# A change to a kernel

A Trainium2 kernel in raw Bass. Each change is traced through the code before it is run; then its result is given, and at the end why.

## The inputs

From the reference program:

~~~python
kernel_name = 'mk_lm_tower_d1_tok_ids768_r4_4eda05'
~~~

The reference program's inputs, by name, type and shape:

~~~text
x: int32 [32, 128]
mask_BS_i1_0: int32 [32, 128]
L0_tok_tok_w: float32 [30522, 192]
L0_tok_pos_w: float32 [128, 192]
L0_tok_type_w: float32 [2, 192]
L0_tok_gamma: float32 [192]
L0_tok_beta: float32 [192]
L0_attn_in_proj_w: float32 [16, 768, 192]
L0_attn_conv_w: float32 [16, 384, 1, 4]
L0_attn_conv_b: float32 [16, 384]
L0_attn_x_proj_w: float32 [16, 80, 384]
L0_attn_dt_proj_w: float32 [16, 384, 48]
L0_attn_dt_proj_b: float32 [16, 384]
L0_attn_A_log: float32 [16, 384, 16]
L0_attn_D: float32 [16, 384]
L0_attn_out_proj_w: float32 [16, 192, 384]
L0_attn_norm_w: float32 [16, 192]
L0_attn_final_norm_w: float32 [192]
L0_ffn_P: float32 [8, 192, 16]
L0_ffn_C: float32 [8, 64, 16]
L0_ffn_W1: float32 [8, 64, 16, 32]
L0_ffn_b1: float32 [8, 64, 32]
L0_ffn_W2: float32 [8, 64, 32, 16]
L0_ffn_b2: float32 [8, 64, 16]
L0_ffn_G1: float32 [128, 64]
L0_ffn_g1b: float32 [64]
L0_ffn_G2: float32 [64, 192]
L0_ffn_g2b: float32 [192]
~~~

## The kernel

This version passes the check below. Parts that the changes do not touch are left out, as marked.

~~~python
from contextlib import ExitStack
import concourse.bass as bass
from concourse import mybir
F32 = mybir.dt.float32
BF16 = mybir.dt.bfloat16
I32 = mybir.dt.int32
ALU = mybir.AluOpType
ACT = mybir.ActivationFunctionType
AX = mybir.AxisListType
NB, S, H = 32, 128, 192
TOK = NB * S
KT, KP = 2, 96
NL, IN, NST, R, KC = 16, 384, 16, 48, 4
IB = IN // 128
CH = 512
CB = CH // S
NCH = TOK // CH
STEPS = NL * NCH
# ... lines 19 to 21 left out
SP, RR, ME, HD, GH = 8, 16, 64, 32, 64
TOPK = 4
TILES = CH // 128
EB = 4
NBLK = ME // EB
class Step:
    def __init__(self, it, s):
        self.it, self.s = it, s
# ... lines 30 to 38 left out
    def tokens(self):
        return bass.ds((self.number() % NCH) * CH, CH)
# ... lines 41 to 45 left out
def lm_tower(nc, ids, type_ids, tok_w, pos_w, type_w, gamma, beta, w_in, w_front, w_dt, w_back, a_log,
             final_w, p_w, c_blocks, w1, b1, w2, b2, g1, g1b, g2, g2b, h_scratch, out, steps=STEPS):
    ctx = ExitStack()
    with ctx:
# ... lines 50 to 53 left out
        def sem(name):
            return ctx.enter_context(nc.semaphore(name))
        x_all = sb("x_all", [KP, KT, TOK])
        c_bc = sb("c_bc", [128, NST, CH])
        u_buf = sb("u_buf", [128, 2, IB, CH])
        z_buf = sb("z_buf", [128, 2, IB, CH])
        ndt = sb("ndt", [128, 2, IB, CH])
        dtu = sb("dtu", [128, 2, IB, CH])
        decay = sb("decay", [128, 3, 2, CB, S])
        state = sb("state", [128, 3, 2, CH])
        state_c = sb("state_c", [128, 3, 2, CH])
        exp_t = sb("exp_t", [128, IB, CH])
        rel_t = sb("rel_t", [128, IB, CH])
        xn = sb("xn", [KP, KT, CH])
        rs = sb("rs", [KP, CH])
        dtr = sb("dtr", [R, CH])
        bc3 = sb("bc3", [96, 2, CH], BF16)
        bc_mid = sb("bc_mid", [96, CH], BF16)
        bc_rest = sb("bc_rest", [96, CH])
        y_rows = sb("y_rows", [128, CH])
        gated = sb("gated", [128, IB, CH])
        sel = sb("sel", [96, 2 * NST, 128], BF16)
        ident = sb("ident", [128, 128])
        nident = sb("nident", [128, 128])
        win_x = sb("win", [128, KT * 2 * IN + KT])
        win = win_x[0:KP, :]
# ... lines 80 to 87 left out
        small = sb("small", [128, 6 * NB])
# ... lines 89 to 97 left out
        b_bank = pb("b_bank", [128, 2, 2, CH])
        y_bank = pb("y_bank", [128, CH])
        c_bank = pb("c_bank", [128, CH])
        f_bank = pb("f_bank", [128, CH])
        k_bank = pb("k_bank", [128, CH])
# ... lines 103 to 162 left out
        mw_in = sem("mw_in")
# ... lines 164 to 177 left out
        xft_ready = sem("xft_ready")
        zt_full = sem("zt_full")
        zt_ready = sem("zt_ready")
        sc_full = sem("sc_full")
        dif_ready = sem("dif_ready")
        exs_ready = sem("exs_ready")
        wt_ready = sem("wt_ready")
        wt_full = sem("wt_full")
        wt_kept = sem("wt_kept")
        whi_ready = sem("whi_ready")
# ... lines 188 to 193 stand in the diff
        hg_ready = sem("hg_ready")
        hg_used = sem("hg_used")
        comb_ready = sem("comb_ready")
        g1_full = sem("g1_full")
        g1_ready = sem("g1_ready")
        o_full = sem("o_full")
        o_ready = sem("o_ready")
        mchain = sem("mchain")
        out_done = sem("out_done")
        stored = sem("stored")
        PROD_BANKS = (k_bank, f_bank, k_bank, f_bank, c_bank, f_bank, k_bank, c_bank, f_bank, k_bank,
                      f_bank, k_bank, f_bank)
# ... lines 206 to 212 left out
        def steps_loop(eng, step):
            step(Step(0, 0), first=True)
            step(Step(0, 1))
            if steps > 4:
                with eng.Fori(1, steps // 2 - 1) as it:
                    step(Step(it, 0))
                    step(Step(it, 1))
            step(Step(0, steps - 2), norm=False)
            step(Step(0, steps - 1), norm=False, front=False)
# ... lines 222 to 225 left out
        typ2 = z_buf[:, :, :, :].rearrange("p a i t -> p (a i t)")
        typ_g = [(typ, typ2)[g // 2][:, (g % 2) * GB * H:(g % 2 + 1) * GB * H].rearrange(
            "p (b h) -> p b h", b=GB) for g in range(GR)]
        sq_g = ndt[:, :, :, :].rearrange("p a i t -> p (a i t)")[:, 0:GB * H].rearrange("p (b h) -> p b h", b=GB)
        x0_g = [dtu[:, :, :, :].rearrange("p a i t -> p (a i t)")[:, g * GB * H:(g + 1) * GB * H].rearrange(
            "p (b h) -> p b h", b=GB) for g in range(2)]
        vecs = exp_t[:, :, :].rearrange("p a b -> p (a b)")
        pos_v, gam_v, bet_v = (vecs[:, i * H:(i + 1) * H] for i in range(3))
        id_v = y_rows[:, 0:2 * NB].bitcast(I32)
# ... lines 235 to 248 stand in the diff
        b2_v = uf[:, 2944:3072].rearrange("p (s m) -> p s m", m=2 * RR)
        g1_v, g1b_v = wfr[:, 0:GH], wfr[0:GH, GH:GH + 1]
        fw_v, g2_v = wbk[:, 0:H], wbk[0:GH + 1, H:2 * H]
        def tiles(v):
            return v.rearrange("p (t h) -> p t h", t=TILES)
        h_in, h2, xf, sqm = (tiles(zf[:, i * TILES * H:(i + 1) * TILES * H]) for i in range(4))
# ... lines 255 to 265 stand in the diff
        top4 = small[:, 96:160].rearrange("p (s k) -> p s k", s=SP)
        den, rden = small[:, 160:168], small[:, 168:176]
        xt_p = b_bank[:, 0, :, 0:2 * H].rearrange("p a (b h) -> p a b h", b=2)
        xft_p = b_bank[0:KP, 1, :, :]
        sc_p = (f_bank, k_bank)
        h1_p, gate_p = (b_bank[:, i, :, :] for i in range(2))
        LOW = -3.0e38
        @block.sync
        def _(sp):
            sp.dma_start(id_v[:, 0:NB], ids).then_inc(ids_in, 16)
            sp.dma_start(id_v[:, NB:2 * NB], type_ids).then_inc(ids_in, 16)
            sp.dma_start(pos_v, pos_w).then_inc(vec_in, 16)
            sp.dma_start(gam_v, gamma.partition_broadcast(128)).then_inc(vec_in, 16)
            sp.dma_start(bet_v, beta.partition_broadcast(128)).then_inc(vec_in, 16)
            def load_layer(layer):
                first = layer * NCH
                later = not isinstance(first, int) or first > 0
                if later:
                    sp.wait_ge(z_ready, first * IB)
                sp.dma_start(win[:, :], w_in[bass.ds(layer, 1)].rearrange("a p m -> (a p) m")).then_inc(ww_in, 16)
                if later:
                    sp.wait_ge(rel_ready, first * IB)
                sp.dma_start(wfr[:, :], w_front[bass.ds(layer, 1)].rearrange("a p m -> (a p) m")).then_inc(wf_in, 16)
                sp.dma_start(wdt[:, :], w_dt[bass.ds(layer, 1)].rearrange("a p m -> (a p) m")).then_inc(wf_in, 16)
                if later:
                    sp.wait_ge(ea_ready, first)
                sp.dma_start(alog[:, :], a_log[bass.ds(layer, 1)].rearrange("a p m -> (a p) m")).then_inc(wa_in, 16)
                if later:
                    sp.wait_ge(x_ready, first * KT)
                sp.dma_start(wbk[:, :], w_back[bass.ds(layer, 1)].rearrange("a p m -> (a p) m")).then_inc(wb_in, 16)
            nl = (steps + NCH - 1) // NCH
            load_layer(0)
            for g in range(GR):
                sp.wait_ge(h_ready, g + 1)
                sp.dma_start(h_scratch[:, g * GB:(g + 1) * GB, :], emb[:, g * GB:(g + 1) * GB, :]).then_inc(h_stored, 16)
            if nl > 1:
                with sp.Fori(1, nl) as layer:
# ... lines 303 to 315 stand in the diff
                sp.sem_inc(stored, 1)
        @block.gpsimd
        def _(pool):
            pool.memset(ident[:, :], 0.0).then_inc(pool_chain, 1)
            pool.memset(nident[:, :], 0.0).then_inc(pool_chain, 1)
            pool.memset(sel[:, :, :], 0.0).then_inc(pool_chain, 1)
            pool.memset(half[:, :], 0.5).then_inc(pool_chain, 1)
            pool.memset(epst[:, :], EPS).then_inc(consts, 1)
            pool.memset(onesm[:, :], 1.0).then_inc(consts, 1)
            pool.memset(decay[:, :, :, :, 0:1], 0.0).then_inc(consts, 1)
            pool.wait_ge(pool_chain, 4)
            for m, fill in ((ident, 1.0), (nident, -1.0)):
# ... lines 328 to 331 left out
            for part in range(3):
                pool.wait_ge(consts, 6 + part)
                pool.affine_select(out=sel[32 * part:32 * part + 32, :, :], in_=sel[32 * part:32 * part + 32, :, :],
# ... lines 335 to 345 left out
            def scale_x(fi):
                pool.wait_ge(rs_ready, fi.count(1, 1))
                pool.wait_ge(xr_ready, fi.count(1, 1))
                pool.tensor_tensor(xn[:, :, :], xn[:, :, :], rs[:, :].unsqueeze(1).to_broadcast([KP, KT, CH]), ALU.mult
                                   ).then_inc(xn_ready, 1)
            def times_c(g, j):
# ... lines 352 to 356 left out
                pool.tensor_tensor(state_c[:, j % 3, :, :], state[:, j % 3, :, :], c_bc[:, 2 * q:2 * q + 2, :],
                                   ALU.mult).then_inc(cm_done, 1)
            def gate_z(g, i):
# ... lines 360 to 362 left out
                pool.tensor_tensor(gated[:, i, :], gated[:, i, :], z_buf[:, g.parity, i, :], ALU.mult
                                   ).then_inc(gz_ready, 1)
            def step(g, first=False, front=True, norm=True):
                for j in range(SLOTS):
                    times_c(g, j)
                    if j == 5 and not first:
# ... lines 369 to 376 left out
            gate_z(Step(0, steps - 1), 2)
        @block.scalar
        def _(act):
            act.wait_ge(consts, 9)
            for g in range(GR):
# ... lines 382 to 390 left out
                for t in range(GB // CB):
                    for k in range(KT):
# ... lines 393 to 395 left out
                        act.activation(x_all[:, k, c * CH:(c + 1) * CH], (f_bank, k_bank)[k][0:KP, :], ACT.Copy
# ... lines 397 to 401 left out
            def ln_square(fi):
                act.wait_ge(norm_full, fi.count(1, 1))
                need(act, xn_ready, fi.count(1, 0))
                act.activation(rs[:, :], f_bank[0:KP, :], ACT.Ln, bias=epst[0:KP, 0:1], scale=1.0 / H
# ... lines 406 to 410 left out
            def weigh_x(fi):
                for k in range(KT):
                    ins = act.activation(xn[:, k, :], x_all[:, k, fi.tokens()], ACT.Copy, scale=nw_v[:, k:k + 1])
# ... lines 414 to 429 left out
            def take_x_proj(fi):
                act.wait_ge(f_full, fi.count(FUSES, XP + 1))
                act.activation(dtr[:, :], PROD_BANKS[XP][0:R, :], ACT.Copy, scale=0.5).then_inc(hi_ready, 1)
                act.activation(bc3[64:96, fi.parity, :], PROD_BANKS[XP][64:96, :], ACT.Copy, scale=half[64:96, 0:1]
                               ).then_inc(hi_ready, 1)
            def middle(fi):
                act.wait_ge(rest_ready, fi.count(1, 1))
                act.activation(bc_mid[64:96, :], bc_rest[64:96, :], ACT.Copy).then_inc(mid_ready, 1)
                act.wait_ge(mid_ready, fi.count(1, 1))
                act.activation(bc3[32:64, fi.parity, :], bc_mid[64:96, :], ACT.Copy).then_inc(parts_ready, 1)
            def abs_relu(fi, m):
# ... lines 441 to 444 left out
                act.activation(rel_t[:, m, :], x, ACT.Relu, bias=dt_b[:, m:m + 1]).then_inc(rel_ready, 1)
# ... lines 446 to 451 left out
            def take_ndt(fi, m):
                act.wait_ge(soft_full, fi.count(IB, m + 1))
                act.activation(ndt[:, fi.parity, m, :], PROD_BANKS[SOFT + m][:, :], ACT.Copy, scale=-1.0
# ... lines 455 to 471 left out
            def keep_c(g, n):
# ... lines 473 to 475 left out
                act.activation(c_bc[:, n, :], c_bank[:, :], ACT.Copy).then_inc(c_kept, 1)
            def keep_y(g, i):
                act.wait_ge(turned, g.count(SLOTS, PAIRS * (i + 1)))
                need(act, k_full, g.count(KUSES, i - (2 if i == 0 else 0)))
                act.activation(y_rows[:, :], y_bank[:, :], ACT.Copy, scale=2.0).then_inc(y_kept, 1)
            def step(g, first=False, front=True, norm=True):
                f, h = g.plus(1), g.plus(2)
                for j in range(SLOTS):
# ... lines 484 to 499 left out
                    if j == 2 and not first:
# ... lines 501 to 553 left out
            soft_ln(p)
            inverse_rms(p.plus(1))
            weigh_x(p.plus(1))
            take_a(p)
            take_ndt(p, 0)
            take_ndt(p, 1)
            act.wait_ge(h_stored, 16 * GR)
            for n in range(2 * C_EARLY - 1):
                keep_c(p, n)
            decays(p, 0)
# ... lines 564 to 569 stand in the diff
                act.wait_ge(xt_full, c + 1)
                act.activation(sqm.rearrange("p (a b) h -> p a b h", a=2), xt_p, ACT.Square).then_inc(xsq_ready, 1)
                act.wait_ge(xss_ready, c + 1)
                act.activation(sm_ln, sm_ss, ACT.Ln, bias=epst[:, 0:1], scale=1.0 / H).then_inc(xln_ready, 1)
                act.wait_ge(xln_ready, c + 1)
                act.activation(sm_rs, sm_ln, ACT.Exp, scale=-0.5).then_inc(xrs_ready, 1)
                act.wait_ge(hc_ready, c + 1)
                act.activation(sqm, xf, ACT.Square).then_inc(hsq_ready, 1)
                act.wait_ge(hvar_ready, c + 1)
                act.activation(sm_vln, sm_var, ACT.Ln, bias=epst[:, 0:1], scale=1.0 / H).then_inc(hln_ready, 1)
                act.wait_ge(hln_ready, c + 1)
                act.activation(sm_rstd, sm_vln, ACT.Exp, scale=-0.5).then_inc(hrs_ready, 1)
                act.wait_ge(xft_full, c + 1)
# ... lines 583 to 588 stand in the diff
                    act.wait_ge(wt_full, c * TILES + (t + 1))
                    act.activation(wt32[:, :, t * 128:(t + 1) * 128],
                                   c_bank[:, :].rearrange("p (s t) -> p s t", s=4), ACT.Copy).then_inc(wt_kept, 1)
                act.wait_ge(wt_kept, c * TILES + TILES)
                act.activation(w_parts[0], wt32, ACT.Copy).then_inc(whi_ready, 1)
                act.wait_ge(wrest_ready, c + 1)
                act.activation(w_parts[1], wrest, ACT.Copy).then_inc(wmid_ready, 1)
                for b in range(SP * NBLK):
                    act.wait_ge(h1_full, c * (SP * NBLK) + (b + 1))
                    if b >= 3:
# ... lines 599 to 604 stand in the diff
                act.activation(g1o[0:GH, :], f_bank[0:GH, :], ACT.Gelu_apprx_tanh, bias=g1b_v).then_inc(g1_ready, 1)
        @block.vector
        def _(dve):
            chain = [0]
            def link(ins):
                chain[0] += 1
                ins.then_inc(dve_chain, 1)
                dve.wait_ge(dve_chain, chain[0])
            def layer_norm(src, dst, k):
                link(dve.tensor_reduce(st_sum, src, AX.X, ALU.add))
                link(dve.tensor_scalar(st_mean, st_sum, 1.0 / H, None, ALU.mult))
                dve.tensor_tensor(dst, src, st_mean.unsqueeze(2).to_broadcast([128, GB, H]), ALU.subtract
                                  ).then_inc(centred, 1)
                dve.wait_ge(squared, k + 1)
                dve.tensor_reduce(st_var, sq_g, AX.X, ALU.add).then_inc(var_ready, 1)
                dve.wait_ge(rstd_ready, k + 1)
                return dve.tensor_tensor(dst, dst, st_rstd.unsqueeze(2).to_broadcast([128, GB, H]), ALU.mult)
            dve.wait_ge(vec_in, 48)
            for g in range(GR):
                e = emb[:, g * GB:(g + 1) * GB, :]
                dve.wait_ge(tok_rows[g], 32 * GB)
                link(dve.tensor_tensor(e, e, pos_v.unsqueeze(1).to_broadcast([128, GB, H]), ALU.add))
                link(dve.tensor_tensor(e, e, typ_g[g], ALU.add))
                link(layer_norm(e, e, 2 * g))
                link(dve.tensor_tensor(e, e, gam_v.unsqueeze(1).to_broadcast([128, GB, H]), ALU.mult))
                link2 = dve.tensor_tensor(e, e, bet_v.unsqueeze(1).to_broadcast([128, GB, H]), ALU.add)
# ... lines 631 to 635 left out
            def tap(fi, m, k):
# ... lines 637 to 642 left out
                ins = dve.scalar_tensor_tensor(out=u[:, :, k:S], in0=f[:, :, 0:S - k],
                                               scalar=conv_w[:, m, KC - 1 - k:KC - k], in1=u[:, :, k:S],
                                               op0=ALU.mult, op1=ALU.add)
                ins.then_inc(tap_done, 1)
            def silu_u(fi, m):
                dve.wait_ge(thu_ready, fi.count(IB, m + 1))
                u = u_buf[:, fi.parity, m, :]
                dve.scalar_tensor_tensor(out=u, in0=exp_t[:, m, :], scalar=1.0, in1=u, op0=ALU.add, op1=ALU.mult
                                         ).then_inc(u_ready, 1)
            def silu_z(fi, m):
                dve.wait_ge(thz_ready, fi.count(IB, m + 1))
                z = z_buf[:, fi.parity, m, :]
                dve.scalar_tensor_tensor(out=z, in0=z, scalar=1.0, in1=PROD_BANKS[IB + m][:, :], op0=ALU.add, op1=ALU.mult
                                         ).then_inc(z_ready, 1)
            def rest(fi):
                dve.wait_ge(hi_ready, fi.count(2, 2))
                dve.scalar_tensor_tensor(out=bc_rest[64:96, :], in0=PROD_BANKS[XP][64:96, :], scalar=half[64:96, 0:1],
                                         in1=bc3[64:96, fi.parity, :], op0=ALU.mult, op1=ALU.subtract
# ... lines 661 to 665 left out
            def one_less(fi, m):
                dve.wait_ge(exp_ready, fi.count(1, 1))
                dve.tensor_scalar(dtu[:, fi.parity, m, :], exp_t[:, m, :], 1.0, -1.0, ALU.add, ALU.add
                                  ).then_inc(w1_ready, 1)
            def take_dtu(fi, m):
                dve.wait_ge(ndt_ready, fi.count(IB, m + 1))
                dve.tensor_tensor(dtu[:, fi.parity, m, :], u_buf[:, fi.parity, m, :], PROD_BANKS[SOFT + m][:, :], ALU.mult
                                  ).then_inc(dtu_ready, 1)
            def drive(g, j):
# ... lines 675 to 678 left out
                b = b_bank[:, j % 2, :, :]
                dve.tensor_tensor(b, dtu[:, g.parity, i, :].unsqueeze(1).to_broadcast([128, 2, CH]), b, ALU.mult
                                  ).then_inc(drive_ready, 1)
            def scan(g, j):
# ... lines 683 to 685 left out
                dve.tensor_tensor_scan(state[:, j % 3, :, :].rearrange("p a t -> p (a t)"),
                                       decay[:, j % 3, :, :, :].rearrange("p a b t -> p (a b t)"),
                                       b_bank[:, j % 2, :, :].rearrange("p a t -> p (a t)"),
                                       0.0, ALU.mult, ALU.add).then_inc(scan_done, 1)
            def gate_d(g, i):
# ... lines 691 to 693 left out
                dve.scalar_tensor_tensor(out=gated[:, i, :], in0=u_buf[:, g.parity, i, :], scalar=d_v[:, i:i + 1],
                                         in1=BACK_BANKS[i][:, :], op0=ALU.mult, op1=ALU.add).then_inc(g_ready, 1)
            def residual(g, k):
                dve.wait_ge(k_full, g.count(KUSES, IB + 1 + k))
                x = x_all[:, k, g.tokens()]
                dve.scalar_tensor_tensor(out=x, in0=BACK_BANKS[IB + k][0:KP, :], scalar=0.25, in1=x,
                                         op0=ALU.mult, op1=ALU.add).then_inc(x_ready, 1)
            def step(g, first=False, front=True, norm=True):
                f = g.plus(1)
                for j in range(SLOTS):
# ... lines 704 to 743 left out
                    if not first:
# ... lines 745 to 754 left out
                silu_z(p, m)
            rest(p)
            lowest(p)
            for m in range(IB):
                one_less(p, m)
            take_dtu(p, 0)
            steps_loop(dve, step)
            last = Step(0, steps - 1)
            gate_d(last, 2)
# ... lines 764 to 782 stand in the diff
                    at[0] += 1
                    ins.then_inc(mchain, 1)
                    dve.wait_ge(mchain, c * ML + (MC + at[0]))
                dve.wait_ge(xsq_ready, c + 1)
                dve.tensor_reduce(sm_ss, sqm, AX.X, ALU.add).then_inc(xss_ready, 1)
                dve.wait_ge(xrs_ready, c + 1)
                mlink(dve.tensor_tensor(h2.rearrange("p (a b) h -> p a b h", a=2), xt_p,
                                        sm_rs.rearrange("p (a b) -> p a b", a=2).unsqueeze(3).to_broadcast([128, 2, 2, H]),
                                        ALU.mult))
                mlink(dve.tensor_tensor(h2, h2, fw_v.unsqueeze(1).to_broadcast([128, TILES, H]), ALU.mult))
                dve.wait_ge(h_back, c * 16 + 16)
                mlink(dve.tensor_tensor(h2, h2, h_in, ALU.add))
                mlink(dve.tensor_reduce(sm_sum, h2, AX.X, ALU.add))
                mlink(dve.tensor_scalar(sm_mean, sm_sum, 1.0 / H, None, ALU.mult))
                dve.tensor_tensor(xf, h2, bc(sm_mean), ALU.subtract).then_inc(hc_ready, 1)
                dve.wait_ge(hsq_ready, c + 1)
# ... lines 799 to 804 stand in the diff
                    dve.wait_ge(sc_full, c * TILES + (t + 1))
                    apart()
                    for s in range(SP):
                        ins = dve.max(top8[:, s, :], p3[:, s, :])
                    mlink(ins)
                    mlink(dve.tensor_copy(top4[:, :, 0:TOPK], top8[:, :, 0:TOPK]))
                    apart()
                    for s in range(SP):
                        ins = dve.match_replace(rep[:, s * ME:(s + 1) * ME], top4[:, s, :], p3[:, s, :], LOW)
                    dve.tensor_tensor(dif.rearrange("p (s m) -> p s m", s=SP), p3,
                                      top8[:, :, 0:1].to_broadcast([128, SP, ME]), ALU.subtract).then_inc(dif_ready, 1)
                    mlink(ins)
                    mlink(dve.tensor_tensor(rep, p, rep, ALU.not_equal))
                    dve.wait_ge(exs_ready, c * TILES + (t + 1))
                    mlink(dve.tensor_tensor(exs, exs, rep, ALU.mult))
                    mlink(dve.tensor_reduce(den, exs.rearrange("p (s m) -> p s m", s=SP), AX.X, ALU.add))
                    mlink(dve.reciprocal(rden, den))
                    dve.tensor_tensor(wt.rearrange("p (s m) -> p s m", s=SP), exs.rearrange("p (s m) -> p s m", s=SP),
                                      rden.unsqueeze(2).to_broadcast([128, SP, ME]), ALU.mult).then_inc(wt_ready, 1)
                dve.wait_ge(whi_ready, c + 1)
                dve.tensor_tensor(wrest, wt32, w_parts[0], ALU.subtract).then_inc(wrest_ready, 1)
                dve.wait_ge(wmid_ready, c + 1)
                dve.tensor_tensor(w_parts[2], wrest, w_parts[1], ALU.subtract).then_inc(wlo_ready, 1)
                for b in range(SP * NBLK):
                    dve.wait_ge(gelu_done, c * (SP * NBLK) + (b + 1))
                    dve.wait_ge(gate_full, c * (SP * NBLK) + (b + 1))
                    if b >= 3:
# ... lines 832 to 837 stand in the diff
                dve.wait_ge(o_ready, c + 1)
                dve.sem_inc(mix_open, 1)
                assert at[0] == ML
        @block.tensor
        def _(pe):
            pe.wait_ge(consts, 9)
            for g in range(GR):
                pe.wait_ge(x0_ready, g + 1)
                for t in range(GB // CB):
                    for k in range(KT):
                        need(pe, x0_kept, (g * (GB // CB) + t) * KT + k - 1)
                        for b in range(CB):
                            ins = pe.transpose((f_bank, k_bank)[k][0:KP, b * S:(b + 1) * S],
                                               x0_g[g % 2][:, t * CB + b, k * KP:(k + 1) * KP], ident[:, :])
                        ins.then_inc(x0_turned, 1)
            def start_product(fi, use, first=False):
                b = fi.plus(-2)
                if use == 0 and not first:
                    pe.wait_ge(dtu_ready, fi.count(IB, -1))
                elif use == 1:
                    if first:
# ... lines 859 to 863 left out
                elif use == 4 and not first:
# ... lines 865 to 868 left out
                elif use == XP:
                    if first:
# ... lines 871 to 879 left out
                elif use == SOFT + 1:
                    if first:
# ... lines 882 to 887 left out
            def norm_sum(fi, first=False):
                pe.wait_ge(sq_ready, fi.count(1, 1))
                if first:
# ... lines 891 to 893 left out
                for k in range(KT):
                    ins = pe.matmul(f_bank[0:KP, :], onesm[:, :], xn[:, k, :], start=(k == 0), stop=(k == KT - 1))
                ins.then_inc(norm_full, 1)
            def in_proj(fi, m, first=False):
                if m == 0:
                    pe.wait_ge(xn_ready, fi.count(1, 1))
                bank = start_product(fi, m, first)
# ... lines 901 to 904 left out
            def x_proj(fi, first=False):
                pe.wait_ge(u_ready, fi.count(IB, IB))
                bank = start_product(fi, XP, first)
# ... lines 908 to 917 left out
            def softplus_first(fi, m, ln_read, first=False):
# ... lines 919 to 922 left out
                bank = start_product(fi, SOFT + m, first)
                pe.matmul(bank[:, :], ident[:, :], exp_t[:, m, :], start=True, stop=False)
                pe.matmul(bank[:, :], ident[:, :], rel_t[:, m, :], start=False, stop=False)
            def softplus_second(fi, m):
# ... lines 927 to 930 left out
                pe.matmul(bank[:, :], ident[:, :], ndt[:, fi.parity, m, :], start=False, stop=False)
                pe.matmul(bank[:, :], nident[:, :], dtu[:, fi.parity, m, :], start=False, stop=True
                          ).then_inc(soft_full, 1)
            def spread_b(g, j):
# ... lines 935 to 938 left out
                for k in range(2):
                    n = 2 * (j % PAIRS) + k
                    ins = pe.matmul(b_bank[:, j % 2, k, :], sel[:, n, :], bc3[:, g.parity, :], start=True, stop=True)
                ins.then_inc(b_full, 1)
            def spread_c(g, n):
# ... lines 944 to 948 left out
                pe.matmul(c_bank[:, :], sel[:, NST + n, :], bc3[:, g.parity, :], start=True, stop=True
                          ).then_inc(c_full, 1)
            def sum_states(g, j):
# ... lines 952 to 955 left out
                for k in range(2):
                    for t in range(TILES):
                        ins = pe.matmul(y_bank[:, t * 128:(t + 1) * 128], state_c[:, j % 3, k, t * 128:(t + 1) * 128],
                                        ident[:, :], start=(q == 0 and k == 0 and t == 0),
                                        stop=(q == PAIRS - 1 and k == 1), is_transpose=True, skip_group_check=True)
                ins.then_inc(turned, 1)
            def y_back(g, i, front=True, final=False):
# ... lines 963 to 974 left out
                for t in range(TILES):
                    ins = pe.transpose(BACK_BANKS[i][:, t * 128:(t + 1) * 128], y_rows[:, t * 128:(t + 1) * 128],
                                       ident[:, :])
                ins.then_inc(k_full, 1)
            def out_proj(g, m):
# ... lines 980 to 982 left out
                for k in range(IB):
                    ins = pe.matmul(BACK_BANKS[IB + m][0:KP, :], w_out_v[:, k, m * KP:(m + 1) * KP], gated[:, k, :],
                                    start=(k == 0), stop=(k == IB - 1))
                ins.then_inc(k_full, 1)
            def step(g, first=False, front=True, norm=True):
                f, h = g.plus(1), g.plus(2)
                b = g.plus(-1)
                for j in range(SLOTS):
# ... lines 991 to 996 left out
                    elif not first:
# ... lines 998 to 1006 left out
                    if j == 4 and not first:
# ... lines 1008 to 1010 left out
                    if j in (7, 8) and not first:
# ... lines 1012 to 1041 left out
            for m in range(2):
                softplus_first(p, m, True, True)
                softplus_second(p, m)
            for n in range(2 * C_EARLY):
                spread_c(p, n)
            spread_b(p, 0)
            steps_loop(pe, step)
            last = Step(0, steps - 1)
            for j in range(SLOTS - 3, SLOTS):
                sum_states(last, j)
# ... lines 1052 to 1058 stand in the diff
                for t in range(TILES):
                    for k in range(KT):
                        ins = pe.transpose(xt_p[:, t // 2, t % 2, k * KP:(k + 1) * KP], xs[:, k, t * 128:(t + 1) * 128],
                                           ident[0:KP, 0:KP])
                ins.then_inc(xt_full, 1)
                pe.wait_ge(xf_ready, c + 1)
                for k in range(KT):
                    for t in range(TILES):
                        ins = pe.transpose(xft_p[:, k, t * 128:(t + 1) * 128], xf[:, t, k * KP:(k + 1) * KP], ident[:, :])
                ins.then_inc(xft_full, 1)
                pe.wait_ge(xft_ready, c + 1)
                for k in range(KT):
# ... lines 1071 to 1076 stand in the diff
                            pe.wait_ge(wt_ready, c * TILES + (t - 1))
                        pe.matmul(sc_p[t % 2][:, :], z_t[:, t * 128:(t + 1) * 128], cb_v, start=True, stop=True
                                  ).then_inc(sc_full, 1)
                    if t >= 1:
                        pe.wait_ge(wt_ready, c * TILES + t)
                        if t >= 2:
                            pe.wait_ge(wt_kept, c * TILES + (t - 1))
                        for sp in range(4):
                            ins = pe.transpose(c_bank[:, sp * 128:(sp + 1) * 128], wt[:, sp * 128:(sp + 1) * 128],
                                               ident[:, :])
                        ins.then_inc(wt_full, 1)
                pe.wait_ge(wt_kept, c * TILES + TILES)
                pe.wait_ge(wlo_ready, c + 1)
# ... lines 1090 to 1107 stand in the diff
                        sp, r = s // 2, 32 * (s // 2)
                        pe.wait_ge(hg_ready, c * (SP * NBLK) + (d + 1))
# ... lines 1110 to 1116 stand in the diff
                pe.wait_ge(g1_ready, c + 1)
                for t in range(TILES):
                    ins = pe.matmul(xt_p[:, t // 2, t % 2, :], g1o[0:GH + 1, t * 128:(t + 1) * 128], g2_v,
                                    start=(t % 2 == 0), stop=True, skip_group_check=True)
                ins.then_inc(o_full, 1)
_INS = ['ids', 'type_ids', 'tok_w', 'pos_w', 'type_w', 'gamma', 'beta', 'w_in', 'w_front', 'w_dt', 'w_back', 'a_log',
        'final_w', 'p_w', 'c_blocks', 'w1', 'b1', 'w2', 'b2', 'g1', 'g1b', 'g2', 'g2b']
def lay_out(inputs):
    import numpy as np
    a = {k: np.asarray(v) for k, v in inputs.items()}
    m = {k[8:]: v for k, v in a.items() if k.startswith("L0_attn_")}
    f = {k[7:]: v for k, v in a.items() if k.startswith("L0_ffn_")}
    cat = np.concatenate
    def blocks(v):
        v = v.reshape(NL, IB, 128, -1)
        return v.transpose(0, 2, 1, 3).reshape(NL, 128, -1)
    x_proj = np.zeros((NL, 96, IN), np.float32)
    x_proj[:, :R] = m["x_proj_w"][:, :R]
    x_proj[:, 64:] = m["x_proj_w"][:, R:]
    in_t = m["in_proj_w"].transpose(0, 2, 1).reshape(NL, KT, KP, 2 * IN).transpose(0, 2, 1, 3).reshape(NL, KP, -1)
    w_in = cat([in_t, m["norm_w"].reshape(NL, KT, KP).transpose(0, 2, 1)], 2)
    w_front = cat([blocks(x_proj.transpose(0, 2, 1)), blocks(m["conv_w"]), blocks(m["conv_b"]),
# ... lines 1139 to 1150 stand in the diff
        "ids": a["x"].T, "type_ids": a["mask_BS_i1_0"].T,
        "tok_w": a["L0_tok_tok_w"], "pos_w": a["L0_tok_pos_w"], "type_w": a["L0_tok_type_w"],
        "gamma": a["L0_tok_gamma"], "beta": a["L0_tok_beta"],
        "w_in": w_in, "w_front": w_front, "w_dt": m["dt_proj_w"].transpose(0, 2, 1), "w_back": w_back,
# ... lines 1155 to 1161 stand in the diff
        "g1": f["G1"], "g1b": f["g1b"].reshape(GH, 1),
        "g2": f["G2"], "g2b": f["g2b"],
    }
def kernel(**inputs):
    import numpy as np
    import concourse.bacc as bacc
    from concourse.bass_utils import run_bass_kernel_spmd
    nc = bacc.Bacc("TRN2", target_bir_lowering=False, num_devices=1)
    laid = lay_out(inputs)
    arrays, args = {}, []
    for name in _INS:
        v = np.ascontiguousarray(laid[name])
        arrays[f"in_{name}_dram"] = v
        args.append(nc.dram_tensor(f"in_{name}_dram", v.shape, mybir.dt.from_np(v.dtype), kind="ExternalInput").ap())
    h_scratch = nc.dram_tensor("h_scratch", (S, NB, H), F32, kind="Internal").ap()
    out = nc.dram_tensor("out_dram", (NB, S, H), F32, kind="ExternalOutput").ap()
    lm_tower(nc, *args, h_scratch, out)
    r = run_bass_kernel_spmd(nc, [arrays], core_ids=[0])
    return r.results[0]["out_dram"]
~~~

## The check

Each version is built for the chip and then run in the instruction-level simulator with its race detector on. The run must end, and the outputs must be finite and agree with the reference within bounds. A version can fail by a data race, a semaphore race, a deadlock, NaN or inf, wrong values, a read of memory that it has not written, or a refusal by the build. The simulator fills memory that was never written with NaN and refuses most reads of bytes that still belong to an earlier tile. The race detector takes semaphore waits and drains, with what follows from them, as order. Queue order serves between TensorE's matmuls and transposes, except in the row-tile case below; on another engine it does not order a compute instruction's write after an earlier compute instruction's read, whatever the distance. It also counts as data races, when nothing orders them, two engines on one PSUM bank and 32-partition quadrant, reads included; two matmuls from different row tiles of one tiling mode into one bank and quadrant; and two Pool instructions in which different Q7 cores both read or both write the same 16 partitions, the cores being counted from each operand's start partition. A wait on an engine's compute instruction covers its earlier compute instructions. Most reads of SBUF or PSUM bytes last written under another tensor's name are refused, padding included.

## Change 1, to the kernel above

~~~diff
--- before.py
+++ after.py
@@ -188,6 +188,17 @@
         wrest_ready = sem("wrest_ready")
         wmid_ready = sem("wmid_ready")
         wlo_ready = sem("wlo_ready")
+        g_in = [sem(f"g_in{i}") for i in range(2)]
+        w1_full = sem("w1_full")
+        w1_hi_ready = sem("w1_hi_ready")
+        w1_rest_ready = sem("w1_rest_ready")
+        w1_mid_ready = sem("w1_mid_ready")
+        w1_built = sem("w1_built")
+        zs_full = sem("zs_full")
+        zhi_ready = sem("zhi_ready")
+        zrest_ready = sem("zrest_ready")
+        zmid_ready = sem("zmid_ready")
+        z_built = sem("z_built")
         h1_full = sem("h1_full")
         gelu_done = sem("gelu_done")
         gate_full = sem("gate_full")
@@ -235,14 +246,26 @@
         st_sum, st_mean, st_var, st_ln, st_rstd = (small[:, i * GB:(i + 1) * GB] for i in range(5))
         def flat(t):
             return t.rearrange("p a i t -> p (a i t)")
+        def exp_flat(t):
+            return t[:, :, :].rearrange("p i t -> p (i t)")
         uf, zf, nf, df = (flat(t[:, :, :, :]) for t in (u_buf, z_buf, ndt, dtu))
         sf, scf = flat(state[:, :, :, :]), flat(state_c[:, :, :, :])
         dcf = decay[:, :, :, :, :].rearrange("p r a b t -> p (r a b t)")
         cf = c_bc[:, :, :].rearrange("p a b -> p (a b)")
-        NW1 = 2 * ME * HD
-        w1_v = cf[:, 0:NW1]
-        w2_v = cf[:, NW1:2 * NW1].rearrange("p (b m) -> p b m", m=2 * RR)
-        gsel = uf[:, 0:2048].bitcast(BF16).rearrange("p (b m) -> p b m", m=128)
+        NW1 = ME * HD
+        rf, gf = exp_flat(rel_t), exp_flat(gated)
+        w1_s = cf.bitcast(BF16).rearrange("p (s m) -> p s m", s=SP)
+        z_s = nf[:, 5 * CH:6 * CH].bitcast(BF16).rearrange("p (r t) -> p r t", r=2)
+        selz = gf[:, CH:3 * CH].rearrange("p (s g r) -> p s g r", s=SP, g=8)
+        z_hi, z_mid = (y_rows[:, i * (CH // 2):(i + 1) * (CH // 2)].bitcast(BF16) for i in range(2))
+        z_rest = win_x[:, 2 * CH:3 * CH]
+        w1_c, w1_rest = dcf[:, 0:NW1], zf[:, 0:NW1]
+        w1_hi, w1_mid = (t[:, 2 * 1024:3 * 1024].bitcast(BF16) for t in (dcf, sf))
+        mid_z, low_z, mid_w, low_w, mid_w2 = (small[:, i:i + 1] for i in range(177, 182))
+        w2_v = [t[:, 0:2048].rearrange("p (b m) -> p b m", m=2 * RR) for t in (uf, df)]
+        g_parts = sel[:, :, :].rearrange("p n m -> p (n m)").rearrange("p (r q t) -> p r q t", r=2, q=4)
+        gsel = df[0:96, 2048:2560].bitcast(BF16).rearrange("p (b m) -> p b m", m=128)
+        id_sum = y_rows[0:96, 0:32]
         cb_v = uf[:, 2048:2560]
         p_v = uf[0:KP, 2560:2816].rearrange("p (k m) -> p k m", k=KT)
         b1_v = uf[:, 2816:2944]
@@ -255,11 +278,18 @@
         xs = exp_t[0:KP, 0:KT, :]
         xf_t = nf[0:KP, 0:KT * CH].rearrange("p (k t) -> p k t", k=KT)
         z_t, comb, g1o = (nf[:, i * CH:(i + 1) * CH] for i in (2, 3, 4))
-        rep, dif, exs, wt = (df[:, i * CH:(i + 1) * CH] for i in range(4))
+        rep, dif, exs = (rf[:, i * CH:(i + 1) * CH] for i in range(3))
+        wt = gf[:, 0:CH]
         wt32 = sf[:, 0:4 * CH].rearrange("p (s t) -> p s t", s=4)
         wrest = dcf[:, 0:4 * CH].rearrange("p (s t) -> p s t", s=4)
         w_parts = [cfx.bitcast(BF16).rearrange("p (s t) -> p s t", s=4)
                    for cfx in (dcf[:, 2048:3072], sf[:, 2048:3072], win_x[:, 0:1024])]
+        W_LOADS = 12
+        b_all = b_bank[:, :, :, :].rearrange("p a b t -> p (a b t)")
+        def selz_of(s):
+            return selz[:, s, :, :].rearrange("p g r -> p (g r)")
+        def zs_bank(s):
+            return gate_p[:, 0, :] if s == 0 else f_bank[:, :]
         hid = scf.rearrange("p (r t) -> p r t", t=CH)
         sm_ss, sm_ln, sm_rs, sm_sum, sm_mean, sm_var, sm_vln, sm_rstd = (small[:, 4 * i:4 * i + 4] for i in range(8))
         top8 = small[:, 32:96].rearrange("p (s k) -> p s k", s=SP)
@@ -303,13 +333,22 @@
                     load_layer(layer)
             sp.wait_ge(h_stored, 16 * GR)
             sp.wait_ge(mix_open, 1)
-            for dst, src in ((w1_v, w1), (w2_v, w2), (cb_v, c_blocks), (p_v, p_w), (b1_v, b1), (b2_v, b2),
+            for dst, src in ((w1_c, w1), (w2_v[0], w2[:, 0:64, :]), (w2_v[1], w2[:, 64:128, :]), (cb_v, c_blocks), (p_v, p_w), (b1_v, b1), (b2_v, b2),
                              (g1_v, g1), (g1b_v, g1b), (fw_v, final_w.partition_broadcast(128)),
                              (g2_v[0:GH, :], g2), (g2_v[GH:GH + 1, :], g2b.rearrange("(a h) -> a h", a=1))):
                 sp.dma_start(dst, src).then_inc(mw_in, 16)
+            sp.wait_ge(w1_built, SP)
             with sp.Fori(0, NCH) as c:
                 sp.wait_ge(mix_open, c + 1)
                 sp.dma_start(h_in, h_scratch[:, bass.ds(c * CB, CB), :]).then_inc(h_back, 16)
+                sp.wait_ge(wlo_ready, c + 1)
+                for pair in range(4):
+                    if pair >= 2:
+                        sp.wait_ge(gate_full, c * (SP * NBLK) + 2 * NBLK * (pair - 1))
+                    for n in range(3):
+                        for q in range(4):
+                            sp.dma_start(g_parts[32 * n:32 * n + 32, pair % 2, q, :],
+                                         w_parts[n][32 * q:32 * q + 32, pair, :]).then_inc(g_in[pair % 2], 16)
                 sp.wait_ge(o_ready, c + 1)
                 sp.dma_start(out[bass.ds(c * CB, CB), :, :].rearrange("b s h -> s b h"), xf).then_inc(out_done, 16)
                 sp.wait_ge(out_done, c * 16 + 16)
@@ -564,6 +603,25 @@
             decays(p, 1)
             steps_loop(act, step)
             keep_y(Step(0, steps - 1), 2)
+            for s in range(SP):
+                act.wait_ge(w1_full, s + 1)
+                if s > 0:
+                    act.wait_ge(w1_rest_ready, s)
+                act.activation(w1_hi, b_all, ACT.Copy).then_inc(w1_hi_ready, 1)
+                act.wait_ge(w1_rest_ready, s + 1)
+                if s > 0:
+                    act.wait_ge(w1_built, s)
+                act.activation(w1_mid, w1_rest, ACT.Copy).then_inc(w1_mid_ready, 1)
+            def z_high(c, s):
+                act.wait_ge(zs_full, c * SP + (s + 1))
+                if s > 0:
+                    act.wait_ge(zrest_ready, c * SP + s)
+                act.activation(z_hi, zs_bank(s), ACT.Copy).then_inc(zhi_ready, 1)
+            def z_middle(c, s):
+                act.wait_ge(zrest_ready, c * SP + (s + 1))
+                if s > 0:
+                    act.wait_ge(z_built, c * SP + s)
+                act.activation(z_mid, z_rest, ACT.Copy).then_inc(zmid_ready, 1)
             with act.Fori(0, NCH) as c:
                 act.wait_ge(mix_open, c + 1)
                 act.activation(xs, x_all[:, :, bass.ds(c * CH, CH)], ACT.Copy).then_inc(xs_ready, 1)
@@ -583,6 +641,8 @@
                 act.activation(xf_t, xft_p, ACT.Copy).then_inc(xft_ready, 1)
                 act.wait_ge(zt_full, c + 1)
                 act.activation(z_t, y_bank[:, :], ACT.Copy).then_inc(zt_ready, 1)
+                z_high(c, 0)
+                z_middle(c, 0)
                 for t in range(TILES):
                     act.wait_ge(dif_ready, c * TILES + (t + 1))
                     act.activation(exs, dif, ACT.Exp).then_inc(exs_ready, 1)
@@ -599,6 +659,10 @@
                         act.wait_ge(hg_ready, c * (SP * NBLK) + (b - 2))
                     act.activation(hid[:, b % 3, :], h1_p[:, b % 2, :], ACT.Gelu_apprx_tanh, bias=b1_v[:, b:b + 1]
                                    ).then_inc(gelu_done, 1)
+                    if b % NBLK == 4 and b // NBLK + 1 < SP:
+                        z_high(c, b // NBLK + 1)
+                    if b % NBLK == 7 and b // NBLK + 1 < SP:
+                        z_middle(c, b // NBLK + 1)
                 act.wait_ge(hg_used, c * (SP * NBLK) + SP * NBLK)
                 act.activation(comb, y_bank[:, :], ACT.Copy).then_inc(comb_ready, 1)
                 act.wait_ge(g1_full, c + 1)
@@ -764,19 +828,58 @@
             residual(last, 0)
             residual(last, 1)
             dve.wait_ge(x_ready, steps * KT)
-            dve.tensor_copy(gsel.rearrange("p b (m h) -> p (b m) h", h=HD),
-                            ident[:, :].unsqueeze(2).to_broadcast([128, 128, HD])).then_inc(mchain, 1)
-            dve.memset(top4, LOW).then_inc(mchain, 1)
-            dve.memset(g1o[GH:GH + 1, :], 1.0).then_inc(mchain, 1)
-            dve.wait_ge(mchain, 3)
+            made = [0]
+            def make(ins):
+                made[0] += 1
+                ins.then_inc(mchain, 1)
+            make(dve.tensor_reduce(id_sum, ident[0:96, 0:96].rearrange("p (a e) -> p e a", a=3), AX.X, ALU.add))
+            make(dve.memset(top4, LOW))
+            make(dve.memset(g1o[GH:GH + 1, :], 1.0))
+            make(dve.memset(selz, 0.0))
+            make(dve.memset(small[:, 177:179], 0.0))
+            make(dve.tensor_reduce(mid_w, nident[:, RR:3 * RR], AX.X, ALU.add))
+            make(dve.tensor_reduce(mid_w2, nident[:, 5 * RR:6 * RR], AX.X, ALU.add))
+            make(dve.tensor_reduce(low_w, nident[:, 2 * RR:3 * RR], AX.X, ALU.add))
+            dve.wait_ge(mchain, made[0])
+            make(dve.tensor_tensor(mid_w, mid_w, mid_w2, ALU.add))
+            make(dve.memset(mid_z[64:128, :], -1.0))
+            make(dve.memset(low_z[96:128, :], -1.0))
+            for first in (0, 4):
+                make(dve.tensor_copy(selz[:, :, first:first + 3, :],
+                                     ident[:, :].rearrange("p (s r) -> p s r", s=SP).unsqueeze(2)
+                                     .to_broadcast([128, SP, 3, RR])))
+            make(dve.tensor_copy(gsel.rearrange("p b (m h) -> p (b m) h", h=HD),
+                                 id_sum.unsqueeze(2).to_broadcast([96, 32, HD])))
+            dve.wait_ge(mchain, made[0])
             dve.sem_inc(mix_open, 1)
-            MC = 3
+            MC = made[0]
             ML = 5 + TILES * 7
+            for s in range(SP):
+                dve.wait_ge(w1_hi_ready, s + 1)
+                if s > 0:
+                    dve.wait_ge(w1_built, s)
+                dve.scalar_tensor_tensor(out=w1_rest, in0=w1_hi, scalar=mid_w, in1=b_all, op0=ALU.mult, op1=ALU.add
+                                         ).then_inc(w1_rest_ready, 1)
+                dve.wait_ge(w1_mid_ready, s + 1)
+                dve.scalar_tensor_tensor(out=w1_s[:, s, :], in0=w1_mid, scalar=low_w, in1=w1_rest,
+                                         op0=ALU.mult, op1=ALU.add).then_inc(w1_built, 1)
+            def z_less_high(c, s):
+                dve.wait_ge(zhi_ready, c * SP + (s + 1))
+                if s > 0:
+                    dve.wait_ge(z_built, c * SP + s)
+                dve.scalar_tensor_tensor(out=z_rest, in0=z_hi, scalar=mid_z, in1=zs_bank(s), op0=ALU.mult, op1=ALU.add
+                                         ).then_inc(zrest_ready, 1)
+            def z_less_middle(c, s):
+                dve.wait_ge(zmid_ready, c * SP + (s + 1))
+                if s > 1:
+                    dve.wait_ge(h1_full, c * (SP * NBLK) + (s - 1) * NBLK)
+                dve.scalar_tensor_tensor(out=z_s[:, s % 2, :], in0=z_mid, scalar=low_z, in1=z_rest,
+                                         op0=ALU.mult, op1=ALU.add).then_inc(z_built, 1)
             def bc(v):
                 return v.unsqueeze(2).to_broadcast([128, TILES, H])
             def apart():
                 dve.memset(small[:, 176:177], 0.0)
-            dve.wait_ge(mw_in, 16 * 11)
+            dve.wait_ge(mw_in, 16 * W_LOADS)
             with dve.Fori(0, NCH) as c:
                 at = [0]
                 def mlink(ins):
@@ -799,6 +902,8 @@
                 dve.tensor_reduce(sm_var, sqm, AX.X, ALU.add).then_inc(hvar_ready, 1)
                 dve.wait_ge(hrs_ready, c + 1)
                 dve.tensor_tensor(xf, xf, bc(sm_rstd), ALU.mult).then_inc(xf_ready, 1)
+                z_less_high(c, 0)
+                z_less_middle(c, 0)
                 for t in range(TILES):
                     p = sc_p[t % 2][:, :]
                     p3 = p.rearrange("p (s m) -> p s m", s=SP)
@@ -832,6 +937,10 @@
                         dve.wait_ge(hg_used, c * (SP * NBLK) + (b - 2))
                     dve.tensor_tensor(hid[:, 3 + b % 3, :], hid[:, b % 3, :], gate_p[:, b % 2, :], ALU.mult
                                       ).then_inc(hg_ready, 1)
+                    if b % NBLK == 5 and b // NBLK + 1 < SP:
+                        z_less_high(c, b // NBLK + 1)
+                    if b % NBLK == 8 and b // NBLK + 1 < SP:
+                        z_less_middle(c, b // NBLK + 1)
                 dve.wait_ge(o_full, c + 1)
                 dve.tensor_tensor(xf.rearrange("p (a b) h -> p a b h", a=2), xt_p,
                                   h2.rearrange("p (a b) h -> p a b h", a=2), ALU.add).then_inc(o_ready, 1)
@@ -1052,7 +1161,19 @@
             y_back(last, 2, final=True)
             out_proj(last, 0)
             out_proj(last, 1)
-            pe.wait_ge(mw_in, 16 * 11)
+            pe.wait_ge(mw_in, 16 * W_LOADS)
+            for s in range(SP):
+                if s > 0:
+                    pe.wait_ge(w1_rest_ready, s)
+                for i in range(NW1 // CH):
+                    ins = pe.matmul(b_bank[:, i // 2, i % 2, :], selz_of(s), w1_c[:, i * CH:(i + 1) * CH],
+                                    start=True, stop=True)
+                ins.then_inc(w1_full, 1)
+            pe.wait_ge(w1_built, SP)
+            def z_to_groups(c, s):
+                if s > 1:
+                    pe.wait_ge(zrest_ready, c * SP + s)
+                pe.matmul(zs_bank(s), selz_of(s), z_t, start=True, stop=True).then_inc(zs_full, 1)
             with pe.Fori(0, NCH) as c:
                 pe.wait_ge(mix_open, c + 1)
                 pe.wait_ge(xs_ready, c + 1)
@@ -1071,6 +1192,7 @@
                     ins = pe.matmul(y_bank[:, :], p_v[:, k, :], xf_t[:, k, :], start=(k == 0), stop=(k == KT - 1))
                 ins.then_inc(zt_full, 1)
                 pe.wait_ge(zt_ready, c + 1)
+                z_to_groups(c, 0)
                 for t in range(TILES + 1):
                     if t < TILES:
                         if t >= 2:
@@ -1090,18 +1212,22 @@
                 for b in range(SP * NBLK + 2):
                     if b < SP * NBLK:
                         s, blk = divmod(b, NBLK)
-                        sp, r = s // 2, 32 * (s // 2)
-                        col = (s % 2) * ME * HD + blk * 128
+                        if blk == 0:
+                            pe.wait_ge(z_built, c * SP + (s + 1))
                         if b >= 2:
                             pe.wait_ge(gelu_done, c * (SP * NBLK) + (b - 1))
-                        pe.matmul(h1_p[:, b % 2, :], w1_v[r:r + 32, col:col + 128], z_t[r:r + 32, :],
+                        pe.matmul(h1_p[:, b % 2, :], w1_s[:, s, blk * 128:(blk + 1) * 128], z_s[:, s % 2, :],
                                   start=True, stop=True).then_inc(h1_full, 1)
+                        if b % (2 * NBLK) == 0:
+                            pe.wait_ge(g_in[(s // 2) % 2], c * (2 * 192) + (s // 4 + 1) * 192)
                         if b >= 2:
                             pe.wait_ge(hg_ready, c * (SP * NBLK) + (b - 1))
-                        for n in range(3):
-                            ins = pe.matmul(gate_p[:, b % 2, :], gsel[:, (s % 2) * NBLK + blk, :], w_parts[n][:, sp, :],
-                                            start=(n == 0), stop=(n == 2))
+                        q = 2 * (s % 2) + blk // 8
+                        ins = pe.matmul(gate_p[:, b % 2, :], gsel[:, blk % 8, :], g_parts[:, (s // 2) % 2, q, :],
+                                        start=True, stop=True)
                         ins.then_inc(gate_full, 1)
+                        if blk == 2 and s + 1 < SP:
+                            z_to_groups(c, s + 1)
                     if b >= 2:
                         d = b - 2
                         s, blk = divmod(d, NBLK)
@@ -1110,7 +1236,7 @@
                         if d % (2 * NBLK) == 0:
                             pe.matmul(y_bank[r:r + 32, :], b2_v[:, sp, :], wt32[:, sp, :], start=True, stop=False)
                         last = d % (2 * NBLK) == 2 * NBLK - 1
-                        ins = pe.matmul(y_bank[r:r + 32, :], w2_v[:, d, :], hid[:, 3 + d % 3, :], start=False, stop=last)
+                        ins = pe.matmul(y_bank[r:r + 32, :], w2_v[d // 64][:, d % 64, :], hid[:, 3 + d % 3, :], start=False, stop=last)
                         ins.then_inc(hg_used, 1)
                 pe.wait_ge(comb_ready, c + 1)
                 pe.matmul(f_bank[0:GH, :], g1_v, comb, start=True, stop=True).then_inc(g1_full, 1)
@@ -1139,12 +1265,10 @@
                    blocks(m["dt_proj_b"])], 2)
     w_back = cat([blocks(m["out_proj_w"].transpose(0, 2, 1)), blocks(m["D"])], 2)
     c_blocks = np.zeros((SP, RR, SP, ME), np.float32)
-    w1 = np.zeros((SP // 2, 2, RR, 2, ME, HD), np.float32)
     w2 = np.zeros((SP, NBLK, EB, HD, 2, RR), np.float32)
     b2 = np.zeros((SP // 2, 2, ME, 2, RR), np.float32)
     for s in range(SP):
         c_blocks[s, :, s] = f["C"][s].T
-        w1[s // 2, s % 2, :, s % 2] = f["W1"][s].transpose(1, 0, 2)
         w2[s, :, :, :, s % 2] = f["W2"][s].reshape(NBLK, EB, HD, RR)
         b2[s // 2, s % 2, :, s % 2] = f["b2"][s]
     return {
@@ -1155,7 +1279,7 @@
         "a_log": blocks(m["A_log"]), "final_w": m["final_norm_w"],
         "p_w": f["P"].transpose(1, 0, 2).reshape(KT, KP, SP * RR).transpose(1, 0, 2),
         "c_blocks": c_blocks.reshape(SP * RR, SP * ME),
-        "w1": w1.reshape(SP * RR, 2 * ME * HD),
+        "w1": f["W1"].transpose(0, 2, 1, 3).reshape(SP * RR, ME * HD),
         "b1": f["b1"].reshape(SP * NBLK, EB * HD).T,
         "w2": w2.reshape(SP * NBLK, EB * HD, 2 * RR).transpose(1, 0, 2),
         "b2": b2.reshape(SP // 2, 2 * ME, 2 * RR).transpose(1, 0, 2),
~~~

### Trace

1. The hunks in order.
   - Semaphores: g_in[0..1], five w1_* and five z*.
   - Views: w1_s on c_bc; z_s on ndt; selz and wt on gated; z_hi, z_mid and id_sum on y_rows; z_rest on win; w1_c and w1_hi on decay; w1_rest on z_buf; w1_mid on state; w2_v on u_buf and dtu; g_parts on sel; gsel on dtu; rep, dif and exs on rel_t; scalars in small.
   - sync: 12 weight loads, w1_built wait, 48 SBUF-to-SBUF DMAs per trip.
   - scalar: the w1 split, z_high and z_middle.
   - vector: setup chain, w1 build, z_less_high and z_less_middle.
   - tensor: w1 spread into b_bank, z spread into gate_p[0] or f_bank, K=128 bf16 h1, one K=96 gate matmul, split w2.
   - host: new w1 layout.

2. Do the views fit and stay apart?
   - decay, state, z_buf, ndt, dtu and u_buf hold 3072 floats each. decay: w1_c 0:2048, w1_hi 2048:3072. ndt: xf_t 0:1024, z_t to 1536, comb to 2048, g1o to 2560, z_s to 3072. dtu: w2_v[1] 0:2048, gsel 2048:2560. u_buf: w2_v[0] ends where cb_v starts.
   - gated has 1536: wt 0:512, selz 512:1536. win has 1538 columns: w_parts[2] 0:1024, z_rest 1024:1536. sel has 32*128 = 4096 bf16 = 2*4*512. c_bc bitcasts to 16384 = 8*2048.
   - small has 192 columns; 177..181 are past rden (168:176) and column 176.
   All fit, and no tensor is new.

3. Does setup write anything still read by the tower? It follows `dve.wait_ge(x_ready, steps * KT)`. The last out_proj reads gated, which follows Pool's gate_z reading z_buf and the y_back transposes reading y_rows. Those follow keep_y, hence all turned counts and Pool's reads of state and c_bc. PE finished out_proj before residual. The DMAs wait on mix_open, raised after a mchain wait that covers earlier DVE work. Ordered.

4. Setup values. id_sum[p,e] sums ident over three blocks of 32, giving 1 where p%32 == e. The first `dve.wait_ge(mchain, made[0])` comes before gsel reads id_sum, before selz copies over its memset, and before mid_z and low_z are partly rewritten. mid_w is -1 on 16..47, plus mid_w2's 80..95; low_w is -1 on 32..47. Memset starts 64 and 96 are quadrant starts. The second wait ends the chain and MC = made[0] keeps later mlink targets exact.

5. w1 arithmetic. selz for s copies rows 16s..16s+15 to groups 0,1,2,4,5,6 and zeros to 3 and 7. The weight groups become hi, mid, low, 0, hi, mid, hi, 0. z gets -1 for mid on 64:128 and for low on 96:128, so its groups are hi, hi, hi, 0, mid, mid, low, 0. The products are hh, hm, hl, mh, mm, lh: the full six-term split. On the host W1 [s,m,r,h] becomes [s,r,m,h], so column m*32+h matches blk*128. Values hold.

6. w1 pipeline.
   - s=0: PE, after mw_in 192 (12 loads counted), fills four banks and w1_full=1. ACT writes w1_hi. DVE waits w1_hi_ready 1 and writes w1_rest. ACT writes w1_mid, DVE writes w1_s[0], w1_built=1.
   - s=1: PE waits w1_rest_ready 1, which follows ACT's bank read too. ACT rewrites w1_hi after w1_rest_ready 1. DVE rewrites w1_rest after w1_built 1, its own completed read, having waited w1_mid_ready 1. ACT rewrites w1_mid after w1_built 1.
   - s=7 is alike. DVE has one PSUM input, and SBUF operands start at partition 0.
   Each write after read has a semaphore.

7. Does the trip overwrite w1_rest early? h_in, h2 and xf lie in zf 0:2304. sync waits `w1_built, SP` before h_in. PE waits it before xt_p, and h2 follows xt_full through xsq and xrs. wrest over w1_c comes later still. That closes it.

8. z for s=0. gate_p[:,0] held xft_p; ACT read it before xft_ready, on which PE waited. ACT reads the bank, then DVE reads after zhi_ready. Gate matmul b=0 overwrites it only after `pe.wait_ge(z_built, c * SP + (s + 1))`. The score loop meanwhile uses f_bank, k_bank and c_bank, so no bank conflict arises.

9. z for s=1..7 in f_bank. s=1 has no zrest wait; the last score user t=2 is covered because PE waited wt_ready c*4+4. s=2 waits zrest_ready c*8+2, the read of s=1 by DVE, itself after ACT's. After s=7, the g1 matmul writes f_bank behind z_built c*8+8. z_s slot 0 at s=2 waits h1_full c*128+16, all of s=0; s=3 waits 32; s=7 waits 96. Across trips, o_full and mix_open cover s=0 and s=1. z_hi and z_mid are guarded by zrest_ready and z_built respectively, z_rest by zmid_ready for ACT's read and z_built for DVE's own.

10. Could that ring deadlock? PE spreads s+1 at blk 2, needing gelu 1 and hg 1. ACT takes it after gelu 4, DVE subtracts after product 5, ACT rounds after gelu 7, and DVE builds after product 8. PE demands it at the next blk 0, b=16. Each step needs only earlier products. At trip 7, s=7, the `< SP` tests stop the spreads. No cycle.

11. The gate DMAs. The source is rows 32q of w_parts[n], the destination 32n. Expert row (s%2)*64 + 4*blk + m gives q = 2*(s%2) + blk//8 and inner row 4*(blk%8)+m, matching gsel. Twelve DMAs add 192. s=0 waits g_in[0] 192c*2+192, s=2 the same on g_in[1], s=4 waits +384, s=6 likewise. Can pair 2's increments meet pair 0's wait? sync issues pair 2 after gate_full c*128+32, which follows PE's wait of 192; pair 3 uses 64. The next trip follows o_ready. The full count is demanded, which is what the Trainium skill's DMA page requires for landed data. wlo_ready follows whi and wmid, so every source is written. In the next trip w_parts is rewritten after mix_open, after PE waited on all copies.

12. Remaining. `w2_v[d // 64][:, d % 64, :]` splits 128 blocks correctly. PE's d branch sets its own sp and r from s after z_to_groups used s. The multi-bank ACT and DVE reads are supported by the skill's advanced-details page, which says trn2 can read several PSUM banks in one instruction. bf16 outputs go to SBUF, not PSUM.

13. Weighing: no fault stands. The riskiest access is the rewrite of g_parts by pair 2, closed by the gate_full wait; next is z's reuse of gate_p[:,0], closed by z_built. The forecast is that the version passes, with residual doubt only in left-out lines.

Verdict before the run: it passes the check (chance of passing: 86 in 100).

### Result

The version passed the check.

## Why change 1 passed

A near version failed with a semaphore race:

~~~text
SemaphoreRace: PE (I-6314) waits for semaphore $191 g_in >= 192, which can be met by SP (I-101) (incremented it to 16), SP (I-102) (incremented it to 32), SP (I-103) (incremented it to 48), SP (I-104) (incremented it to 64), SP (I-105) (incremented it to 80), SP (I-106) (incremented it to 96), SP (I-107) (incremented it to 112), SP (I-108) (incremented it to 128), SP (I-109) (incremented it to 144), SP (I-110) (incremented it to 160), SP (I-111) (incremented it to 176), SP (I-112) (incremented it to 192) and also by SP (I-104) (incremented it to 64), SP (I-105) (incremented it to 80), SP (I-106) (incremented it to 96), SP (I-107) (incremented it to 112), SP (I-108) (incremented it to 128), S [cut]
~~~

From that version to this one:

~~~diff
--- before.py
+++ after.py
@@ -189,5 +189,5 @@
         wmid_ready = sem("wmid_ready")
         wlo_ready = sem("wlo_ready")
-        g_in = sem("g_in")
+        g_in = [sem(f"g_in{i}") for i in range(2)]
         w1_full = sem("w1_full")
         w1_hi_ready = sem("w1_hi_ready")
@@ -349,5 +349,5 @@
                         for q in range(4):
                             sp.dma_start(g_parts[32 * n:32 * n + 32, pair % 2, q, :],
-                                         w_parts[n][32 * q:32 * q + 32, pair, :]).then_inc(g_in, 16)
+                                         w_parts[n][32 * q:32 * q + 32, pair, :]).then_inc(g_in[pair % 2], 16)
                 sp.wait_ge(o_ready, c + 1)
                 sp.dma_start(out[bass.ds(c * CB, CB), :, :].rearrange("b s h -> s b h"), xf).then_inc(out_done, 16)
@@ -1220,5 +1220,5 @@
                                   start=True, stop=True).then_inc(h1_full, 1)
                         if b % (2 * NBLK) == 0:
-                            pe.wait_ge(g_in, c * (4 * 192) + (s // 2 + 1) * 192)
+                            pe.wait_ge(g_in[(s // 2) % 2], c * (2 * 192) + (s // 4 + 1) * 192)
                         if b >= 2:
                             pe.wait_ge(hg_ready, c * (SP * NBLK) + (b - 1))
@@ -1300,5 +1300,5 @@
     h_scratch = nc.dram_tensor("h_scratch", (S, NB, H), F32, kind="Internal").ap()
     out = nc.dram_tensor("out_dram", (NB, S, H), F32, kind="ExternalOutput").ap()
-    lm_tower(nc, *args, h_scratch, out, steps=4)
+    lm_tower(nc, *args, h_scratch, out)
     r = run_bass_kernel_spmd(nc, [arrays], core_ids=[0])
     return r.results[0]["out_dram"]
~~~

The easiest place to break is the twelve copies per pair into `g_parts`. Pairs 0 and 1 are issued with no wait between them, since only `if pair >= 2:` adds one.

In the near version both pairs incremented one `g_in`, so 24 DMAs could be in flight when PE waited for 192. The message says that this wait can be met by I-101 to I-112, and also by a set that starts at I-104. That list is cut; likely it goes on into pair 1's copies. 192 then did not prove that pair 0 had landed. The rule is in the message, and the Trainium skill's DMA page gives the same hazard for DMAs in flight on one semaphore.

Here `.then_inc(g_in[pair % 2], 16)` gives each parity its own count. Pair 2 returns to `g_in[0]` only after `gate_full` reaches `c*128 + 32`. PE reaches that after passing the wait for `c*384 + 192` at b=0. Pair 3 needs `c*128 + 64`, which comes after the `g_in[1]` wait at b=32. Pairs of the next trip follow `o_ready`. Each wait therefore needs every increment issued so far on its semaphore. Whether the near version goes wrong on a chip was not run.

The trace in hindsight. The forecast was right. Step 11 decided it: it asked whether pair 2's increments can meet pair 0's wait, and closed that with `gate_full` at 32 and 64 against targets of 192 and 384. Recounted: 12 copies of 16 make 192, two pairs per semaphore make 384 per trip, and s=0, 2, 4, 6 wait at b=0, 32, 64, 96. It did not dwell on pairs 0 and 1 being in flight together, which the split by parity covers. Step 3 rested partly on left-out lines of `gate_z` and `y_back`. The pass settles for the checker that doubt, the reuse of `gate_p[:, 0, :]` and `f_bank`, and the small rings of `z_rest` and `z_s`.

To carry over. When a kernel starts two groups of DMAs without a wait between them, check that each group that is waited for on its own has its own semaphore, and that a group reusing a semaphore is issued only after the consumer has passed the earlier wait for the full count, or after the increments which that wait counts.
